# A change to a kernel

A Trainium2 kernel in raw Bass. Each change is traced through the code before it is run; then its result is given, and at the end why.

## The kernel

This version passes the check below. Parts that the changes do not touch are left out, as marked.

~~~python
from contextlib import ExitStack
import numpy as np
import concourse.bass as bass
from concourse import mybir
F32 = mybir.dt.float32
F16 = mybir.dt.float16
I32 = mybir.dt.int32
F32R = mybir.dt.float32r
ALU = mybir.AluOpType
ACT = mybir.ActivationFunctionType
AX = mybir.AxisListType
P = 128
BATCH, TOK, D = 4, 512, 256
CTX = 1601
KD = D // P
# ... lines 16 to 25 left out
E, H = 8, 1024
HT = H // P
TOP = (4, 2)
EPS = 1e-5
SCALE = 1.0 / float(np.sqrt(np.float32(D)))
BLOCK = 256
BT = BLOCK // P
NB = BATCH * TOK // BLOCK
M = NB * BT
SPARE = BATCH * TOK
ROWS = SPARE + BLOCK
ROW = D + E
STAGE = 1024
NSTAGE = 3
_COLS = [
    ("bq_c", KD), ("bv_s", KD), ("bq_s", KD), ("bk_c", KD), ("bv_c", KD), ("bg", KD),
    ("bq1", KD), ("bv1", KD), ("b1", E * HT), ("mixing", 2 * TT), ("gates", 4),
    ("lower", E * E), ("token", NT), ("spare", BT), ("gate_b", E), ("bk_s", KD), ("bk1", KD), ("router0", KD * E), ("router1", KD * E),
    ("bo", D), ("ident", P),
# ... lines 45 to 54 left out
class Queue:
    def __init__(self, sem):
        self.sem, self.steps, self.count = sem, [], 0
    def do(self, step, after=()):
        need = {}
        for sem, value in after:
            if value > need.get(sem.name, (None, 0))[1]:
                need[sem.name] = (sem, value)
        self.steps.append((step, list(need.values())))
        self.count += 1
        return (self.sem, self.count)
    def plain(self, step):
        self.steps.append(("plain", step))
    def only_if(self, register, above):
        self.steps.append(("if", register, above, self.count))
    def end_ifs(self):
        self.steps.append(("end", self.count))
    def last(self):
        return (self.sem, self.count)
# ... lines 74 to 76 left out
    def _emit(self, engine, passed, depth):
        while self.at < len(self.steps):
# ... lines 79 to 84 left out
            elif entry[0] == "if":
                _, register, above, count = entry
# ... lines 87 to 89 left out
                if end > count:
                    with engine.Else():
                        if count:
                            engine.wait_ge(self.sem, count)
                        engine.nop().then_inc(self.sem, end - count)
# ... lines 95 to 97 left out
            else:
                step, need = entry
                for sem, value in need:
                    if passed.get(sem.name, 0) < value:
                        engine.wait_ge(sem, value)
                        passed[sem.name] = value
                step(engine).then_inc(self.sem, 1)
class Loads:
    def __init__(self):
        self.steps, self.total = [], {}
    def do(self, dst, src, sem, after=()):
        self.total[sem.name] = self.total.get(sem.name, 0) + 16
        self.steps.append((dst, src, sem, list(after)))
        return (sem, self.total[sem.name])
    def emit(self, engine):
        passed = {}
        for dst, src, sem, after in self.steps:
            for s, value in after:
# ... lines 116 to 118 left out
            engine.dma_start(dst, src).then_inc(sem, 16)
# ... lines 120 to 122 left out
        self.ready, self.free = [], []
# ... lines 124 to 132 left out
class Ring:
    def __init__(self, bufs):
        self.bufs, self.n = bufs, 0
    def take(self):
        b = self.bufs[self.n % len(self.bufs)]
        self.n += 1
        return b
def build(nc, t, out):
    ctx = ExitStack()
    with ctx:
        def sem(name):
            return ctx.enter_context(nc.semaphore(name))
        pe, act, dve, pool = (Queue(sem(f"{n}_steps")) for n in ("pe", "act", "dve", "pool"))
        loads = Loads()
        engines = (pe, act, dve, pool)
        def sb(name, shape, dtype=F32, stack=ctx):
            return stack.enter_context(nc.sbuf_tensor(name, shape, dtype))
        def pair(name, shape, stack=ctx):
            hi, lo = sb(name + "_hi", shape, F32R, stack), sb(name + "_lo", shape, F32R, stack)
            whole = tuple(slice(None) for _ in shape)
# ... lines 153 to 156 left out
        b2 = sb("b2", [E, D])
        stage = sb("stage", [P, NSTAGE, STAGE])
# ... lines 159 to 161 left out
        half = sb("half_consts", [P, 3 * P + M], F16)
        before, ones, places, tiles_m = (half[:, i * P:i * P + n] for i, n in enumerate((P, P, P, M)))
# ... lines 164 to 191 left out
        norm_in, norm_out = Norm("norm_in"), Norm("norm_out")
        s_small, s_b2 = sem("small_in"), sem("b2_in")
        s_half = sem("half_in")
        s_x = [sem(f"x_in{b}") for b in range(3)]
        s_rows = [sem(f"rows_out{i}") for i in range(2)]
        s_acc = [sem(f"residual_out{i}") for i in range(2)]
        slots = Ring([Buf(stage[:, i, :]) for i in range(NSTAGE)])
        for i, s in enumerate(slots.bufs):
            s.sem = sem(f"stage{i}_in")
        def col(name, i=None, n=1):
            a, b = COL[name]
            return small[:, a:b] if i is None else small[:, a + i:a + i + n]
        ident = col("ident")
        t_small = loads.do(small[:, :], t["small"], s_small)
        rows_d = [nc.dram_tensor(f"rows{i}", (ROWS, ROW), F32, kind="Internal").ap() for i in range(2)]
        acc_d = [nc.dram_tensor("residual0", (ROWS, D), F32, kind="Internal").ap(), out]
        t_half, t_b2 = (s_half, 16), (s_b2, 16)
        def later_loads():
            loads.do(half[:, :], t["half"], s_half)
            loads.do(b2[:, :], t["b2"], s_b2)
            zeros = f32(turned.hi).rearrange("p k t -> p (k t)")[:, 0:BT * ROW].rearrange("p (t d) -> p t d", t=BT)
            t_zero = dve.do(lambda e: e.memset(zeros, 0.0))
            for i in range(2):
                for d, w, q in ((rows_d[i], ROW, s_rows[i]), (acc_d[i], D, s_acc[i])):
                    turned.free.append(loads.do(d[SPARE:ROWS, :].rearrange("(t p) d -> p t d", p=P), zeros[:, :, 0:w],
                                                q, [t_zero]))
        t_mh = pool.do(lambda e: e.memset(minus_half[:, :], -0.5))
        t_tanh = act.do(lambda e: e.activation(tanh_g[:, :], col("gates"), ACT.Tanh), [t_small])
        t_bg = dve.do(lambda e: e.tensor_scalar(half_bg[:, :], col("bg"), 0.5, None, ALU.mult), [t_small])
        t_bo = dve.do(lambda e: e.tensor_scalar(col("bo"), col("bo"), tanh_g[:, 1:2], None, ALU.mult), [t_tanh])
        t_sp = dve.do(lambda e: e.tensor_copy(small_p.hi, small[:, PAIRED[0]:PAIRED[1]]), [t_small])
        t_sp = dve.do(lambda e: e.tensor_tensor(small_p.lo, small[:, PAIRED[0]:PAIRED[1]], f32(small_p.hi),
                                                ALU.subtract), [t_sp])
        small_p.ready = [t_sp]
# ... lines 226 to 242 stand in the diff
            return mm
        def split(src, hi, lo, after, bias=None):
            if bias is None:
                a = act.do(lambda e: e.activation(hi, src, ACT.Copy), after)
                return dve.do(lambda e: e.tensor_tensor(lo, src, f32(hi), ALU.subtract), [a, *after])
            a = act.do(lambda e: e.activation(hi, src, ACT.Identity, bias=bias), after)
            return dve.do(lambda e: e.scalar_tensor_tensor(lo, src, bias, f32(hi), ALU.add, ALU.subtract), [a, *after])
        def norm_measure(nb, x, ready):
            for i in range(TT):
                v = dve.do(lambda e, i=i: e.bn_stats(nb.stats[:, i, :], x.ap[:, i, :]), [*ready, *nb.free])
            for i in range(TT):
                v = dve.do(lambda e, i=i: e.bn_aggr(nb.moments[:, i, :], nb.stats[:, i, :]), [v])
            v = dve.do(lambda e: e.tensor_scalar(nb.rstd[:, :], nb.moments[:, :, 1], EPS, None, ALU.add), [v])
            nb.ready = [pool.do(lambda e: e.tensor_tensor(nb.rstd[:, :], nb.rstd[:, :], minus_half[:, :], ALU.pow), [v, t_mh])]
        def norm_apply(nb, x):
            for i in range(TT):
                v1 = dve.do(lambda e, i=i: e.tensor_scalar(xn.ap[:, i, 0:D], x.ap[:, i, :], nb.moments[:, i, 0:1],
                                                           nb.rstd[:, i:i + 1], ALU.subtract, ALU.mult),
                            [*nb.ready, *x.ready, *xn.free])
            xn.ready, xn.free, nb.free = [v1], [], [v1]
        def norm_turn(dst, banks):
            made = []
            for k in range(KD):
                bank = banks.take()
                def turn(e, k=k, bank=bank):
                    for i in range(TT):
                        mm = e.transpose(bank.ap[:, i * P:(i + 1) * P], xn.ap[:, i, k * P:(k + 1) * P], ident)
                    return mm
                m = pe.do(turn, [*xn.ready, *bank.free])
                bank.free = [split(bank.ap, dst.hi[:, k, :], dst.lo[:, k, :], [m, *dst.free])]
                made += bank.free
            xn.free = [m]
            dst.ready, dst.free = made, []
        def barrier():
            return [q.last() for q in engines]
        class Operands:
            def __init__(self, layer, free):
                n = f"a{layer}_"
                self.layer, self.stack = layer, ExitStack()
                self.weights = pair(n + "weights", [P, t[f"aw{layer}"].shape[1]], self.stack)
                self.ctx_c = pair(n + "ctx_cols", [P, KD, CTXP], self.stack)
                self.ctx_r = pair(n + "ctx_rows", [P, CT, D], self.stack)
                for b in (self.weights, self.ctx_c, self.ctx_r):
# ... lines 286 to 308 stand in the diff
            st = ExitStack()
            two_way = layer == 0
            n = f"a{layer}_"
            gate_col = tanh_g[:, 2 * 0 + layer:2 * 0 + layer + 1]
            weights, ctx_c, ctx_r, w_ready = ops.weights, ops.ctx_c, ops.ctx_r, ops.w_ready
            xl = pair(n + "xl", [P, KD, TOK], st)
            y = None if two_way else pair(n + "y", [P, KD, TOK], st)
            s0, s1, s3, s4 = (pair(n + f"cols{i}", [P, KD, TOK], st) for i in range(4))
            s2 = turned
            probs = Ring([Buf(sb(n + f"probs{i}", [P, CTXP], F32, st)[:, :]) for i in range(2)])
            pt = Ring([pair(n + f"probs_t{i}", [P, TOK], st) for i in range(3)])
            pt_tail = pair(n + "probs_t_tail", [P, P], st)
            mixed = Ring([Buf(sb(n + f"mixed{i}", [P, D], F32, st)[:, :]) for i in range(2)])
            work = Buf(sb(n + "work", [P, KD, TOK], F32, st)[:, :, :])
            pc = Buf(sb(n + "pc", [P, TT, TOK], F32, st)[:, :, :]) if two_way else None
            xs_ = [Buf(sb(n + f"x{i}", [P, TT, D], F32, st)[:, :, :]) for i in range(2 if two_way else 3)]
            rrow = work.ap[0:1, 0, :]
            rcol = Buf(sb(n + "rcol", [P, TT], F32, st)[:, :])
            NS = 4
            cells = [[Buf(sb(n + f"cell{i}_{j}", [P, 2], F32, st)[:, :]) for j in range(NS)] for i in range(4)]
            top, nbias, sums, rinv = (Ring(c) for c in cells)
            everything = [xl, s0, s1, s3, s4, *xs_, work, rcol, *probs.bufs, *pt.bufs, pt_tail, *mixed.bufs]
            everything += [b for c in cells for b in c] + ([pc] if two_way else [y])
            for b in everything:
                b.free = list(start)
            s2.free = [*s2.free, *start]
            bank = [Buf(ps[:, i, :]) for i in range(8)]
            for b in bank:
                b.free = list(start)
            banks = Ring(bank[4:7])
            mix_bank = bank[7]
            score_banks = bank[:4]
            def wt(i, k, a=0, n=P):
                o = (i * KD + k) * D + a
                return weights.hi[:, o:o + n], weights.lo[:, o:o + n]
# ... lines 344 to 350 stand in the diff
                made = []
                for m in range(KD):
                    bk = banks.take()
                    def mms(e, m=m, bk=bk):
                        for k in range(KD):
                            mm = three(e, bk.ap, wt(w, k, m * P), (src.hi[:, k, :], src.lo[:, k, :]), k == 0, k == KD - 1)
                        return mm
                    p = pe.do(mms, [*w_ready[w // 2], *src.ready, *bk.free])
                    bk.free = [split(bk.ap, dst.hi[:, m, :], dst.lo[:, m, :], [p, *dst.free], bias and bias(m))]
                    made += bk.free
                src.free = [p]
                dst.ready, dst.free = made, []
                return p
            def query_bias(q, name):
                bk = banks.take()
                def mms(e):
                    for k in range(KD):
                        mm = three(e, bk.ap[0:1, :], pcol(name, k, 1), (q.hi[:, k, :], q.lo[:, k, :]), k == 0, k == KD - 1)
                    return mm
                p = pe.do(mms, [*small_p.ready, *q.ready, *bk.free])
                a = act.do(lambda e: e.activation(rrow, bk.ap[0:1, :], ACT.Copy), [p, *work.free])
                bk.free = [a]
                bk2 = banks.take()
                def turn(e):
                    for i in range(TT):
                        mm = e.transpose(bk2.ap[:, i:i + 1], rrow[:, i * P:(i + 1) * P], ident[0:1, 0:1])
                    return mm
                p2 = pe.do(turn, [a, *bk2.free])
                work.free = [p2]
                v = dve.do(lambda e: e.tensor_copy(rcol.ap, bk2.ap[:, 0:TT]), [p2, *rcol.free])
                bk2.free = [v]
                rcol.ready, rcol.free = [v], []
                return p
            class Tile:
# ... lines 385 to 420 left out
            groups = [list(range(a, min(a + TT, CT))) for a in range(0, CT, TT)]
            def turn_probs(o):
                o.turned = []
                for kts in groups:
# ... lines 425 to 434 left out
                    o.turned.append((kts, dst, w, dst.ready))
                o.p.free = [p]
            def mix(o):
                for kts, dst, w, ready in o.turned:
                    def mms(e, kts=kts, dst=dst, w=w):
                        for j, kt in enumerate(kts):
                            c = slice(j * P, (j + 1) * P)
                            mm = three(e, mix_bank.ap[:, 0:D], (dst.hi[0:w, c], dst.lo[0:w, c]),
# ... lines 443 to 451 left out
                a = act.do(lambda e: e.activation(o.mixed.ap, mix_bank.ap[:, 0:D], ACT.Copy, scale=o.rinv.ap[:, 0:1]),
# ... lines 453 to 469 left out
            def attend(g, dst, fill):
                tiles = []
                for i in range(TT + 2):
                    if 1 <= i <= TT:
                        turn_probs(tiles[i - 1])
                    if i < TT:
                        tiles.append(scores(i, g))
# ... lines 477 to 486 left out
            def load_x(b):
                xb = xs_[b % len(xs_)]
                src = x_d[b * TOK:(b + 1) * TOK, :].rearrange("(t p) d -> p t d", p=P)
                xb.ready, xb.free = [loads.do(xb.ap, src, s_x[b % len(xs_)], [*xb.free, *x_there])], []
# ... lines 491 to 504 left out
            fills = [[] for _ in range(SLOTS)]
            xb = load_x(0)
            to_load = []
            norm_measure(norm_in, xb, xb.ready)
            if two_way:
                ops.load_weights(0, act, dve)
                to_load = ops.context(0, act, dve)
# ... lines 512 to 517 left out
            if two_way:
                start_loads(1)
                ops.load_weights(WKC // 2, act, dve)
                fills[0] += [lambda: start_loads(2), lambda: start_loads(CTX_R - 2), later_loads]
                fills[1] += [lambda: ops.load_weights(WV // 2)]
                fills[2] += [lambda: ops.load_weights(WG // 2)]
            x_next = None
            for b in range(BATCH):
                more = b + 1 < BATCH
                def back_keys():
                    project(WKC, xl, s3, lambda m: col("bk_c", m))
                    made = []
                    for h in range(2):
                        bk = banks.take()
                        def mms(e, h=h, bk=bk):
                            for j in range(2):
                                c = slice((2 * h + j) * P, (2 * h + j + 1) * P)
                                for k in range(KD):
                                    mm = three(e, bk.ap[:, j * D:(j + 1) * D], (xl.hi[:, k, c], xl.lo[:, k, c]),
                                               wt(WVC, k, 0, D), k == 0 and j == 0, k == KD - 1)
                            return mm
                        p = pe.do(mms, [*w_ready[WVC // 2], *xl.ready, *bk.free])
                        bk.free = [split(bk.ap, s0.hi[:, h, :], s0.lo[:, h, :], [p, *s0.free])]
                        made += bk.free
                    s0.ready, s0.free, xl.free = made, [], [p]
# ... lines 543 to 548 left out
                if more:
# ... lines 550 to 552 left out
                    fills[TT - 1 if two_way else 0].append(next_x)
                    fills[TT].append(lambda: norm_measure(norm_in, x_next, x_next.ready))
                    fills[TT + 1].append(lambda: norm_apply(norm_in, x_next))
                    if not two_way:
                        to_load += ops.context(b + 1)
# ... lines 558 to 561 left out
                attend(gs[b % 2], s2, lambda i: [piece() for piece in fills[i]])
                fills = [[] for _ in range(SLOTS)]
                if more and two_way:
                    to_load += ops.context(b + 1)
                if two_way:
# ... lines 567 to 612 left out
                    def turn_pc(j):
# ... lines 614 to 621 left out
                        turned_pc.append((dst, p))
                    turn_pc(0)
                    turn_pc(1)
                    for j in range(TT):
                        dst = turned_pc[j][0]
                        def mms(e, j=j, dst=dst):
                            for m in range(KD):
                                o = (j % 2) * D + m * P
# ... lines 630 to 639 left out
                    made = []
                    for m in range(KD):
                        acc[m].free = [split(acc[m].ap, s3.hi[:, m, :], s3.lo[:, m, :], [p, *s3.free], col("bv_c", m))]
                        made += acc[m].free
                    s3.ready, s3.free = made, []
# ... lines 645 to 650 left out
                    made = []
                    gate_banks = [banks.take() for _ in range(KD)]
                    for src, f0 in ((s1, 0), (s3, KD)):
                        for m in range(KD):
                            bk = gate_banks[m]
                            def mms(e, m=m, bk=bk, src=src, f0=f0):
                                for k in range(KD):
                                    o = (WG * KD + f0 + k) * D + m * P
                                    mm = three(e, bk.ap, (weights.hi[:, o:o + P], weights.lo[:, o:o + P]),
                                               (src.hi[:, k, :], src.lo[:, k, :]), f0 + k == 0, f0 + k == 2 * KD - 1)
                                return mm
                            p = pe.do(mms, [*w_ready[WG // 2], *src.ready, *(bk.free if f0 == 0 else [])])
                            if f0:
# ... lines 664 to 667 left out
                                made.append(a)
                    t_gate = p
                    v = dve.do(lambda e: e.scalar_tensor_tensor(diff, work.ap, 1.0, diff, ALU.add, ALU.mult),
                               [*made, t_diff])
# ... lines 672 to 680 left out
                    for h in range(2):
                        bk = banks.take()
                        def turn(e, h=h, bk=bk):
                            for j in range(2):
                                c = slice((2 * h + j) * P, (2 * h + j + 1) * P)
                                for k in range(KD):
                                    o = j * D + k * P
# ... lines 688 to 698 left out
                else:
                    xl_b = xls[b % 2]
                    start_loads(1)
                    made = []
                    for m in range(KD):
# ... lines 704 to 708 left out
                        p = pe.do(mms, [*w_ready[WV // 2], *s2.ready, *bk.free])
# ... lines 710 to 715 left out
                        made.append(split(work.ap[:, m, :], y.hi[:, m, :], y.lo[:, m, :], [v, *y.free]))
                    s2.free = [p]
                    xl_b.free = [*xl_b.free, v]
                    work.free = made
                    y.ready, y.free = made, []
# ... lines 721 to 724 left out
                    def output(xb=xb):
                        for h in range(2):
                            bk = banks.take()
                            def mms(e, h=h, bk=bk):
                                for j in range(2):
                                    c = slice((2 * h + j) * P, (2 * h + j + 1) * P)
                                    for k in range(KD):
                                        mm = three(e, bk.ap[:, j * D:(j + 1) * D], (y.hi[:, k, c], y.lo[:, k, c]),
                                                   wt(WO, k, 0, D), k == 0 and j == 0, k == KD - 1)
                                return mm
                            p = pe.do(mms, [*w_ready[WO // 2], *y.ready, *bk.free])
# ... lines 736 to 744 left out
                pieces = route(layer, b, xb, banks)
# ... lines 746 to 752 left out
                if more:
                    for i in range(2):
                        fills[i].append(lambda: start_loads(1))
                    for i, piece in enumerate(pieces):
                        fills[i].append(piece)
                    xb = x_next
            if not two_way:
                pieces.pop(0)()
# ... lines 761 to 765 left out
        def route(layer, b, xb, banks):
# ... lines 767 to 769 left out
            def find_logits():
                norm_turn(turned, banks)
                bk = banks.take()
                def mms(e):
                    for k in range(KD):
                        mm = three(e, bk.ap[0:E, :], pcol(f"router{layer}", k * E, E),
# ... lines 776 to 781 left out
            def choose():
# ... lines 783 to 789 left out
                if layer == 0:
# ... lines 791 to 808 left out
                s["chosen"] = v = dve.do(lambda e: e.tensor_scalar(ch, rank[:, :, :], float(TOP[layer]), None, ALU.is_lt), [v])
# ... lines 810 to 815 left out
            def weigh():
                gate_col = tanh_g[:, 2 + layer:3 + layer]
                weights = xn.ap[:, :, D:ROW]
# ... lines 819 to 821 left out
                s["weights"] = dve.do(lambda e: e.scalar_tensor_tensor(
                    weights, logits[:, :, :], gate_col, total[:, :].unsqueeze(2).to_broadcast([P, TT, E]),
                    ALU.mult, ALU.mult), [v, t_tanh, *xn.ready])
                dst = rows_d[layer][b * TOK:(b + 1) * TOK, :].rearrange("(t p) d -> p t d", p=P)
                xn.free = [*xn.free, loads.do(dst, xn.ap, s_rows[layer], [s["weights"], *xn.ready])]
                if layer == 0:
# ... lines 828 to 853 left out
            def send_residual():
                dst = acc_d[layer][b * TOK:(b + 1) * TOK, :].rearrange("(t p) d -> p t d", p=P)
                xb.free = [loads.do(dst, xb.ap, s_acc[layer], xb.ready)]
            def turn_weights():
                bk = banks.take()
                def turn(e):
                    for i in range(TT):
                        mm = e.transpose(bk.ap[0:E, i * P:(i + 1) * P], xn.ap[:, i, D:ROW], ident)
                    return mm
                p = pe.do(turn, [s["weights"], *bk.free])
                xn.free.append(p)
                s["turned"] = act.do(lambda e: e.activation(logits_row, bk.ap[0:E, :], ACT.Copy), [p, *routed])
                bk.free = [s["turned"]]
            def add_biases():
                for h in range(2):
                    bk = banks.take()
                    def mms(e, h=h, bk=bk):
                        for j in range(2):
                            c = slice((2 * h + j) * P, (2 * h + j + 1) * P)
                            mm = e.matmul(bk.ap[:, j * D:(j + 1) * D], logits_row[:, c], b2[:, :],
# ... lines 874 to 904 left out
            def weigh_and_place():
                weigh()
                if layer == 1:
                    turn_weights()
                mark(0)
            def put_first():
                if layer == 1:
# ... lines 912 to 918 left out
            def put_rest():
                put(2)
                put(3)
            assert TT == 4
            return [find_logits, choose, weigh_and_place, put_first, put_second, put_rest]
        def finish_lists(banks):
            bk = banks.take()
            p = pe.do(lambda e: e.matmul(bk.ap[:, 0:E], ones, earlier[:, NT, :], start=True, stop=True,
                                         skip_group_check=True), [*routed, *bk.free])
            c = dve.do(lambda e: e.tensor_copy(counts_i[:, :], bk.ap[0:1, 0:E]), [p, *routed])
            bk.free = [c]
            spare = col("spare").unsqueeze(1).to_broadcast([P, E * NB, BT])
            ls = lists[:, :].rearrange("p (a t) -> p a t", t=BT)
            t_ = place3.rearrange("p (a t) -> p a t", t=BT)
            v = dve.do(lambda e: e.scalar_tensor_tensor(t_, ls, 0.0, spare, ALU.is_equal, ALU.mult), [*routed])
            v = dve.do(lambda e: e.scalar_tensor_tensor(list_i[:, :], lists[:, :], -1.0, place3, ALU.add, ALU.add), [v])
            return [v], [c]
        def experts(layer, start, pieces, bank, banks, prefetch):
            st = ExitStack()
            n = f"m{layer}_"
            gelu = (ACT.Gelu_apprx_tanh, ACT.Gelu)[layer]
            up_d, down_d = t[f"up{layer}"], t[f"down{layer}"]
            ups = [pair(n + f"up{i}", [P, KD, H], st) for i in range(2)]
            downs = [pair(n + f"down{i}", [P, HT, D], st) for i in range(2)]
            firsts, others = ([Buf(sb(n + f"{w}{i}", [P, BT, ROW], F32, st)[:, :, :]) for i in range(2)]
                              for w in ("first_block", "other_block"))
            for i in range(2):
                firsts[i].sem, others[i].sem = sem(n + f"first_in{i}"), sem(n + f"other_in{i}")
                firsts[i].count = 0
            xt = pair(n + "xt", [P, KD, BLOCK], st)
            act_out = Ring([Buf(sb(n + f"act_out{i}", [P, BLOCK], F32, st)[:, :]) for i in range(3)])
            hidden = [pair(n + f"hidden{f}", [P, BLOCK], st) for f in range(HT)]
            y = Buf(sb(n + "y", [P, BT, D], F32, st)[:, :, :])
            w_now, w_prev = (Buf(sb(n + f"w{i}", [P, BT], F32, st)[:, :]) for i in range(2))
# ... lines 953 to 976 stand in the diff
            list_ready, counts_ready = finish_lists(banks)
            s_add = sem(n + "added")
# ... lines 979 to 985 stand in the diff
                b.free = [*b.free, *start]
            def counters(e, r):
                for key in ("adds", "others0", "others1"):
                    r[key] = e.alloc_register(n + key)
                    e.reg_mov(r[key], 0)
            pool.plain(counters)
            def others_in(i):
                def step(e):
                    e.wait_ge(others[i].sem, e.snap(pool.registers[f"others{i}"]))
                    e.wait_ge(pool.sem, before_step)
                    return e.nop()
                before_step = pool.count
                return pool.do(step)
            def gather_done(e_, j):
                g = others[j % 2] if j else firsts[e_ % 2]
                g.ready = [others_in(j % 2) if j else (g.sem, g.count)]
                return g
            def gather(e_, j):
                g = others[j % 2] if j else firsts[e_ % 2]
                rows = [list_i[:, e_ * M + j * BT + i:e_ * M + j * BT + i + 1] for i in range(BT)]
                def step(e):
                    for i in range(BT):
                        e.indirect_dma_start(out=g.ap[:, i, :], out_offset=None, in_=rows_d[layer],
                                             in_offset=bass.IndirectOffsetOnAxis(ap=rows[i], axis=0)).then_inc(g.sem, 16)
                    if j:
                        r = pool.registers[f"others{j % 2}"]
                        e.reg_add(r, r, 16 * BT)
                    e.wait_ge(pool.sem, before_step)
                    return e.nop()
                landed = []
                if j and not (e_ == 0 and j <= 2):
                    landed = [others_in(j % 2)]
                before_step = pool.count
                pool.do(step, [*list_ready, rows_ready, *landed, *g.free])
                if j == 0:
                    g.count += 16 * BT
            def add_done():
                def step(e):
                    e.wait_ge(s_add, e.snap(pool.registers["adds"]))
                    e.wait_ge(pool.sem, before_step)
# ... lines 1026 to 1028 left out
            def add():
                def step(e):
                    for i in range(BT):
                        e.indirect_dma_start(out=acc_d[layer], out_offset=bass.IndirectOffsetOnAxis(ap=i_out.ap[:, i:i + 1], axis=0),
                                             in_=y.ap[:, i, :], in_offset=None, compute_op=ALU.add).then_inc(s_add, 16)
                    e.reg_add(pool.registers["adds"], pool.registers["adds"], 16 * BT)
                    e.wait_ge(pool.sem, before_step)
                    return e.nop()
                before_step = pool.count
                pool.do(step, [acc_ready, *y.ready, *i_out.ready])
            def now_is_before():
                w_prev.ready = [dve.do(lambda e: e.tensor_copy(w_prev.ap, w_now.ap), [*w_prev.free, *w_now.ready])]
                i_prev.ready = [dve.do(lambda e: e.tensor_copy(i_prev.ap, i_now.ap), [*i_prev.free, *i_now.ready])]
            def block_in(e_, j, g):
                now_is_before()
                v = dve.do(lambda e: e.tensor_copy(w_now.ap, g.ap[:, :, D + e_]), [*w_prev.ready, *g.ready])
                w_now.ready = [v]
                o = e_ * M + j * BT
                v2 = dve.do(lambda e: e.tensor_copy(i_now.ap, list_i[:, o:o + BT]), [*i_prev.ready, *list_ready])
                i_now.ready = [v2]
# ... lines 1049 to 1056 left out
                src = x_bank.ap.rearrange("p (k t) -> p k t", k=KD)
                x_bank.free = [split(src, xt.hi, xt.lo, [p, *xt.free])]
                xt.ready = x_bank.free
            def up(e_, f):
                u, bk, a_, hb = ups[e_ % 2], up_banks.take(), act_out.take(), hidden[f]
                fs = slice(f * P, (f + 1) * P)
                dst = bk.ap[:, 0:BLOCK]
                def mms(e):
                    for k in range(KD):
                        mm = three(e, dst, (u.hi[:, k, fs], u.lo[:, k, fs]), (xt.hi[:, k, :], xt.lo[:, k, :]),
                                   k == 0, k == KD - 1)
                    return mm
                p = pe.do(mms, [*u.ready, *xt.ready, *bk.free])
                bias = {} if layer == 0 else {"bias": col("b1", e_ * HT + f)}
                a = act.do(lambda e: e.activation(a_.ap, dst, gelu, **bias), [p, *a_.free])
                bk.free = [a]
                a2 = act.do(lambda e: e.activation(hb.hi, a_.ap, ACT.Copy), [a, *hb.free])
                v = dve.do(lambda e: e.tensor_tensor(hb.lo, a_.ap, f32(hb.hi), ALU.subtract), [a2, *hb.free])
                a_.free, hb.ready, xt.free, u.free = [v], [v], [p], [p]
            def down(e_, f):
                d, hb = downs[e_ % 2], hidden[f]
                def mms(e):
                    for i in range(BT):
                        mm = three(e, y_bank.ap[:, i * D:(i + 1) * D], (hb.hi[:, i * P:(i + 1) * P], hb.lo[:, i * P:(i + 1) * P]),
                                   (d.hi[:, f, :], d.lo[:, f, :]), f == 0 and i == 0, f == HT - 1)
                    return mm
                p = pe.do(mms, [*d.ready, *hb.ready, *y_bank.free])
                hb.free = d.free = y_bank.ready = [p]
            def block_out():
                for i in range(BT):
                    a = act.do(lambda e, i=i: e.activation(y.ap[:, i, :], y_bank.ap[:, i * D:(i + 1) * D], ACT.Copy,
                                                           scale=w_prev.ap[:, i:i + 1]),
                               [*y_bank.ready, *w_prev.ready, *y.free])
                v = dve.do(lambda e: e.tensor_copy(i_out.ap, i_prev.ap), [*i_prev.ready, *y.free])
                y_bank.free, w_prev.free, i_prev.free, y.ready, i_out.ready = [a], [a], [v], [a], [v]
            y.ready = [pool.do(lambda e: e.memset(y.ap, 0.0), y.free)]
            spare = col("spare")
            for b in (i_out, i_now):
                b.ready = [dve.do(lambda e, b=b: e.tensor_scalar(b.ap, spare, -1.0, None, ALU.add), [t_small, *b.free])]
            w_now.ready = [dve.do(lambda e: e.memset(w_now.ap, 0.0), w_now.free)]
            def get_counts(e, r):
                for sem_, value in counts_ready:
                    e.wait_ge(sem_, value)
                for e_ in range(E):
                    r[e_] = e.snap(e.value_load(counts_i[0:1, e_:e_ + 1], min_val=0, max_val=BATCH * TOK))
            for q in (pe, act, dve):
                q.plain(get_counts)
            gather(0, 0)
            add()
# ... lines 1106 to 1111 stand in the diff
                    if j:
                        for q in engines:
                            q.only_if(e_, BLOCK * j)
                    g = gather_done(e_, j)
                    if j + 1 < NB and not (e_ == 0 and j <= 1):
                        gather(e_, j + 1)
                    if j == 0 and e_ + 1 < E:
# ... lines 1119 to 1140 stand in the diff
                    q.end_ifs()
            y.free = [add_done()]
            now_is_before()
            for f in range(HT):
                down(E - 1, f)
            block_out()
# ... lines 1147 to 1160 stand in the diff
        block = ctx.enter_context(nc.Block())
        @block.sync
        def _(e):
            loads.emit(e)
            e.wait_ge(*done)
        @block.tensor
        def _(e):
            pe.emit(e)
        @block.scalar
        def _(e):
            act.emit(e)
        @block.vector
        def _(e):
            dve.emit(e)
        @block.gpsimd
        def _(e):
            pool.emit(e)
def columns(w):
    a, b = w.shape
    return w.reshape(a // P, P, b).transpose(1, 0, 2).reshape(P, -1)
def kernel(**inputs):
    import concourse.bacc as _bacc
    from concourse.bass_utils import run_bass_kernel_spmd as _run
    g = {k: np.asarray(v) for k, v in inputs.items()}
    a = {}
    a["x"] = g["x"].reshape(BATCH * TOK, D)
    ctx = g["ctx_1024"]
    padded = np.concatenate([ctx, np.repeat(ctx[:, -1:], CTXP - CTX, axis=1)], axis=1)
    a["ctx_cols"] = padded.transpose(0, 2, 1).reshape(BATCH, KD, P, CTXP).transpose(0, 2, 1, 3)
    rows = np.concatenate([ctx, np.repeat(ctx[:, -1:], CT * P - CTX, axis=1)], axis=1)
    a["ctx_rows"] = rows.reshape(BATCH, CT, P, D).transpose(0, 2, 1, 3)
    one = np.float32(1)
    pos = (np.arange(TOK, dtype=np.float32) + np.float32(0.5)) * np.float32(CTX / TOK) - np.float32(0.5)
    pos = np.clip(pos, np.float32(0), np.float32(CTX - 1))
    lo = np.floor(pos).astype(np.int32)
    hi = np.minimum(lo + 1, CTX - 1)
# ... lines 1197 to 1204 left out
    a["aw1"] = np.concatenate([columns(w) for w in (
# ... lines 1206 to 1224 left out
    a["small"] = np.concatenate([parts[n] for n, _ in _COLS], axis=1)
    a["half"] = np.concatenate([np.triu(np.ones((P, P)), 1), np.ones((P, P)), np.tile(np.arange(P), (P, 1)),
# ... lines 1227 to 1229 left out
    for name, v in a.items():
        v = np.ascontiguousarray(v)
        arrays[f"in_{name}"] = v
        handles[name] = nc.dram_tensor(f"in_{name}", v.shape, mybir.dt.from_np(v.dtype), kind="ExternalInput").ap()
    out = nc.dram_tensor("out_x", (ROWS, D), F32, kind="ExternalOutput").ap()
    build(nc, handles, out)
    r = _run(nc, [arrays], core_ids=[0])
    return r.results[0]["out_x"][:BATCH * TOK].reshape(BATCH, TOK, D)
~~~

## The check

Each version is built for the chip and then run in the instruction-level simulator with its race detector on. The run must end, and the outputs must be finite and agree with the reference within bounds. A version can fail by a data race, a semaphore race, a deadlock, NaN or inf, wrong values, a read of memory that it has not written, or a refusal by the build. The simulator fills memory that was never written with NaN and refuses most reads of bytes that still belong to an earlier tile.

## Change 1, to the kernel above

~~~diff
--- before.py
+++ after.py
@@ -226,17 +226,22 @@
         def pcol(name, i, n):
             a = COL[name][0] - PAIRED[0] + i
             return small_p.hi[:, a:a + n], small_p.lo[:, a:a + n]
-        def bring(src, n, hi, lo, after, first=dve, second=pool):
+        def fetch(src, n):
             slot = slots.take()
-            landed = loads.do(slot.ap[:, :n], src, slot.sem, slot.free)
+            slot.ready = [loads.do(slot.ap[:, :n], src, slot.sem, slot.free)]
+            return slot, n
+        def convert(piece, hi, lo, after, first=dve, second=pool):
+            slot, n = piece
             view = slot.ap[:, :n]
             if len(hi.shape) == 3:
                 view = view.rearrange("p (a b) -> p a b", a=hi.shape[1])
             copy = (lambda e: e.activation(hi, view, ACT.Copy)) if first is act else (lambda e: e.tensor_copy(hi, view))
-            made = first.do(copy, [landed, *after])
+            made = first.do(copy, [*slot.ready, *after])
             made = second.do(lambda e: e.tensor_tensor(lo, view, f32(hi), ALU.subtract), [made, *after])
             slot.free = [made]
             return made
+        def bring(src, n, hi, lo, after, first=dve, second=pool):
+            return convert(fetch(src, n), hi, lo, after, first, second)
         def three(e, dst, lhs, rhs, first, last):
             for n, (a, b) in enumerate(((lhs[0], rhs[0]), (lhs[0], rhs[1]), (lhs[1], rhs[0]))):
                 mm = e.matmul(dst, a, b, start=first and n == 0, stop=last and n == 2, skip_group_check=True)
@@ -286,23 +291,31 @@
                     b.free = list(free)
                 self.w_ready = {}
                 self.first = dve if layer == 0 else act
+            def fetch_weights(self, i, first=None, second=pool):
+                a, b = i * STAGE, (i + 1) * STAGE
+                w, piece = self.weights, fetch(t[f"aw{self.layer}"][:, i * STAGE:(i + 1) * STAGE], STAGE)
+                def rest():
+                    self.w_ready[i] = [convert(piece, w.hi[:, a:b], w.lo[:, a:b], w.free, first or self.first, second)]
+                return rest
             def load_weights(self, i, first=None, second=pool):
-                a, b = i * STAGE, (i + 1) * STAGE
-                w = self.weights
-                self.w_ready[i] = [bring(t[f"aw{self.layer}"][:, a:b], STAGE, w.hi[:, a:b], w.lo[:, a:b], w.free,
-                                         first or self.first, second)]
+                self.fetch_weights(i, first, second)()
             def context(self, b, first=None, other=pool):
                 c_, r_, first = self.ctx_c, self.ctx_r, first or self.first
                 def some_cols(k, h, second):
                     half = CTXP // 2
                     c = slice(h * half, (h + 1) * half)
-                    ready = bring(t["ctx_cols"][b, :, k, c], half, c_.hi[:, k, c], c_.lo[:, k, c], c_.free, first, second)
-                    c_.ready = [*c_.ready, ready] if (k, h) != (0, 0) else [ready]
+                    piece = fetch(t["ctx_cols"][b, :, k, c], half)
+                    def rest():
+                        ready = convert(piece, c_.hi[:, k, c], c_.lo[:, k, c], c_.free, first, second)
+                        c_.ready = [*c_.ready, ready] if (k, h) != (0, 0) else [ready]
+                    return rest
                 def some_rows(a, second):
                     m = min(TT, CT - a)
-                    ready = bring(t["ctx_rows"][b, :, a:a + m, :], m * D, r_.hi[:, a:a + m, :],
-                                  r_.lo[:, a:a + m, :], r_.free, first, second)
-                    r_.ready = [*r_.ready, ready] if a else [ready]
+                    piece = fetch(t["ctx_rows"][b, :, a:a + m, :], m * D)
+                    def rest():
+                        ready = convert(piece, r_.hi[:, a:a + m, :], r_.lo[:, a:a + m, :], r_.free, first, second)
+                        r_.ready = [*r_.ready, ready] if a else [ready]
+                    return rest
                 return ([lambda k=k, h=h: some_cols(k, h, (pool, other)[h]) for k in range(KD) for h in range(2)]
                         + [lambda a=a: some_rows(a, (pool, other)[a // TT % 2]) for a in range(0, CT, TT)])
         def attention(layer, ops, start, x_d, x_there):
@@ -344,7 +357,7 @@
             def start_loads(number):
                 for _ in range(number):
                     if to_load:
-                        to_load.pop(0)()
+                        to_load.pop(0)()()
             def load_sel(b, which):
                 s4.ready = [bring(t["ctx_picked"][b, which], KD * TOK, s4.hi, s4.lo, s4.free)]
             def project(w, src, dst, bias, ready=None):
@@ -953,24 +966,29 @@
             i_now, i_prev, i_out = (Buf(sb(n + f"i{i}", [P, BT], I32, st)[:, :]) for i in range(3))
             more_slots = [Buf(sb(n + f"stage{i}", [P, STAGE], F32, st)[:, :]) for i in range(1 if prefetch else 3)]
             for i, b in enumerate(more_slots):
-                b.sem, b.free = sem(n + f"stage{i}_in"), list(start)
-            own_slots, slots.bufs = slots.bufs, slots.bufs + more_slots
+                b.sem = sem(n + f"stage{i}_in")
             def free_memory(*bufs):
                 for b in bufs:
                     b.free = list(start)
             free_memory(*ups, *downs)
-            def load_expert(e_, piece, first=dve, second=dve):
-                u, d = ups[e_ % 2], downs[e_ % 2]
+            def fetch_expert(e_, piece):
+                h = HT // 2
                 if piece < KD:
-                    src = up_d[e_].rearrange("(k p) f -> p k f", p=P)[:, piece, :]
-                    u.ready = [bring(src, H, u.hi[:, piece, :], u.lo[:, piece, :], u.free, first)]
+                    return fetch(up_d[e_].rearrange("(k p) f -> p k f", p=P)[:, piece, :], H)
+                a = (piece - KD) * h
+                return fetch(down_d[e_].rearrange("(f p) d -> p f d", p=P)[:, a:a + h, :], h * D)
+            def convert_expert(e_, piece, fetched, first=dve, second=dve):
+                u, d, h = ups[e_ % 2], downs[e_ % 2], HT // 2
+                if piece < KD:
+                    u.ready = [convert(fetched, u.hi[:, piece, :], u.lo[:, piece, :], u.free, first, pool)]
                 else:
-                    h = HT // 2
                     a = (piece - KD) * h
-                    src = down_d[e_].rearrange("(f p) d -> p f d", p=P)[:, a:a + h, :]
-                    d.ready = [bring(src, h * D, d.hi[:, a:a + h, :], d.lo[:, a:a + h, :], d.free, first, second)]
+                    d.ready = [convert(fetched, d.hi[:, a:a + h, :], d.lo[:, a:a + h, :], d.free, first, second)]
+            quarters = [fetch_expert(0, piece) for piece in range(NSTAGE)]
             for piece in range(4):
-                load_expert(0, piece, act, pool)
+                convert_expert(0, piece, quarters[piece], act, pool)
+                if len(quarters) < 4:
+                    quarters.append(fetch_expert(0, len(quarters)))
                 pieces.pop(0)()
             while pieces:
                 pieces.pop(0)()
@@ -979,7 +997,8 @@
             rows_ready = (s_rows[layer], loads.total[s_rows[layer].name])
             acc_ready = (s_acc[layer], loads.total[s_acc[layer].name])
             start = [*start, *barrier(), rows_ready, acc_ready]
-            free_memory(*firsts, *others, xt, *act_out.bufs, *hidden, y, w_now, w_prev, i_now, i_prev, i_out)
+            own_slots, slots.bufs = slots.bufs, slots.bufs + more_slots
+            free_memory(*more_slots, *firsts, *others, xt, *act_out.bufs, *hidden, y, w_now, w_prev, i_now, i_prev, i_out)
             up_banks = Ring(bank[0:5])
             x_bank, y_bank = bank[5], bank[6]
             for b in bank:
@@ -1106,6 +1125,7 @@
             gather(0, 1)
             gather(0, 2)
             pool.plain(get_counts)
+            fetched = []
             for e_ in range(E):
                 for j in range(NB):
                     first = e_ == 0 and j == 0
@@ -1119,22 +1139,29 @@
                         gather(e_ + 1, 0)
                     y.free = [add_done()]
                     block_in(e_, j, g)
-                    ups_, downs_ = list(range(HT)), list(range(HT))
+                    downs_ = [] if first else list(range(HT))
                     before_e = e_ if j else e_ - 1
-                    if not first:
-                        for _ in range(3):
-                            down(before_e, downs_.pop(0))
-                    for _ in range(HT):
-                        f = ups_.pop(0)
+                    next_weights = j == 0 and e_ + 1 < E
+                    if next_weights:
+                        quarters = [fetch_expert(e_ + 1, piece) for piece in range(2)]
+                    for f in downs_[:3]:
+                        down(before_e, f)
+                    downs_ = downs_[3:]
+                    for f in range(HT):
                         up(e_, f)
-                        if not first and downs_:
+                        if downs_:
                             down(before_e, downs_.pop(0))
                             if not downs_:
                                 block_out()
-                        if j == 0 and e_ + 1 < E and f in (0, 2, 4, 5):
-                            load_expert(e_ + 1, (0, 2, 4, 5).index(f))
-                        if j == 0 and e_ and f >= HT - 2 and prefetch:
-                            prefetch.pop(0)()
+                        if j == 0 and f < 2 and fetched:
+                            fetched.pop(0)()
+                        if next_weights:
+                            if 0 < f <= 2:
+                                quarters.append(fetch_expert(e_ + 1, f + 1))
+                            if f in (3, 4, 5, 6):
+                                convert_expert(e_ + 1, f - 3, quarters[f - 3])
+                            if f == HT - 1:
+                                fetched = [prefetch.pop(0)() for _ in range(min(2, len(prefetch)))]
                     if not first:
                         add()
                 for q in engines:
@@ -1147,14 +1174,13 @@
             add()
             t_done = add_done()
             routed[:] = [t_done, t_done]
-            for load in prefetch:
-                load()
+            assert not prefetch
             slots.bufs = own_slots
             st.close()
             return t_done
         routed_0 = attention(0, Operands(0, []), [], t["x"], [])
         ops_1 = Operands(1, routed_0[0])
-        ahead = [lambda i=i: ops_1.load_weights(i, dve, dve) for i in range(t["aw1"].shape[1] // STAGE)]
+        ahead = [lambda i=i: ops_1.fetch_weights(i, dve, dve) for i in range(t["aw1"].shape[1] // STAGE)]
         done = experts(0, *routed_0, [*ahead, *ops_1.context(0, dve, dve)])
         routed_1 = attention(1, ops_1, barrier(), acc_d[0], [done])
         done = experts(1, *routed_1, [])
~~~

### Trace

1. Hunks in order.
- `bring` becomes `fetch` (takes a slot, issues the DMA, sets `slot.ready`) plus `convert` (copy, subtract, sets `slot.free`). `stage` slots and their semaphores.
- `Operands`: `fetch_weights` returns `rest`. `some_cols` and `some_rows` fetch, then return `rest`.
- `start_loads`: a second call, `()()`.
- `experts` prologue: three pieces of expert 0 fetched first, the fourth inside the loop. `more_slots` join the ring later, with a later `free`.
- Main loop: fetches before the downs and at f = 1, 2; converts at f = 3..6; two prefetch fetches at f = 7, converted at f = 0, 1 of the next expert.
- Tail: `assert not prefetch`; `ahead` uses `fetch_weights`.
No tensor shape, PSUM bank or allocation changes.

2. The central hazard. `fetch` waits on `slot.free`, but only `convert` renews it with `slot.free = [made]`. If a slot is taken again before its convert is recorded, the DMA overwrites unread data and `slot.ready` is replaced. So the question is whether outstanding fetches ever exceed the ring, and whether converts follow fetch order.

3. Attention and `load_weights`: `self.fetch_weights(i, first, second)()` and `to_load.pop(0)()()` convert at once, leaving zero outstanding. `ops.context` yields lambdas returning `rest`, so two calls fit. `load_sel` still uses `bring`. Other users of `to_load` would be in left-out lines.

4. Prologue, ring of 3 (`NSTAGE = 3`): `quarters = [fetch_expert(0, piece) for piece in range(NSTAGE)]` makes 3 outstanding, slots s, s+1, s+2. At piece 0, convert frees s; `len(quarters) < 4` holds, and piece 3 takes s again with the new `slot.free`. At pieces 1, 2, 3 the length is 4, so nothing more is fetched. The converts run 0, 1, 2, 3, and piece 3 reads s with its second `ready` value. Zero remain outstanding.

5. Ring change: `slots.bufs = slots.bufs + more_slots` comes after those converts. Modulus goes from 3 to 4 in layer 0 (prefetch present) and to 6 in layer 1. `n` keeps its value, so the ring may resume at any slot; with none outstanding, each slot's own `free` is correct. The new slots get `free_memory(*more_slots, ...)`, whose `start` now includes `barrier()`. That covers everything queued earlier, including the last routing pieces, so bytes reused from closed tensors are ordered.

6. Layer 0, e_ = 0, j = 0. `fetched` is empty. Q0, Q1 before the loop (2 outstanding); f = 1 fetches piece 2 (3), f = 2 piece 3 (4). The ring has 4. f = 3..6 convert 0..3 (0 left). f = 7 fetches A, B, into the slots of Q0, Q1, already freed at f = 3, 4.

7. e_ = 1, j = 0. A, B outstanding; Q0, Q1 go to the slots of the old Q2, Q3, freed at f = 5, 6: 4 outstanding, exactly full. f = 0 runs `fetched.pop(0)()`, which converts A. f = 1 converts B first, then fetches piece 2 into A's slot; f = 2 fetches piece 3 into B's slot. Maximum 4 again. f = 3..6 drain, f = 7 refills two. The trip repeats through e_ = 6 as long as `prefetch` holds pieces, FIFO throughout. At e_ = 7 `next_weights` is false; any leftover `fetched` would be converted at f = 0, 1, and no new fetch is made. Nothing is outstanding when `slots.bufs = own_slots` runs.

8. Layer 1: `prefetch` is `[]`, so `fetched` is always empty and at most 4 of 6 slots are busy.

9. Can `assert not prefetch` fire? Two per expert for e_ = 0..6 gives 14. `context` gives 4 column pieces and, with 13 row tiles in steps of 4 (CTX 1601 over 128), 4 row pieces: 8. That leaves 6 for `ahead`, i.e. 12 matrices of 512 columns. The assembly of `aw1` is left out; printed layer-1 uses are a few matrices such as WV and WO, so 6 pieces seems ample, though the width is not shown.

10. Overwriting expert weights. `downs[(e_ + 1) % 2]` is the buffer of expert e_ - 1, whose last downs run inside e_, j = 0. Downs 0..2 go before the loop, then one after each `up`: f = 0 → 3, 1 → 4, 2 → 5, 3 → 6, 4 → 7. The down converts are pieces 2, 3 at f = 5, 6, hence recorded after down 7, and `d.free` is read inside `convert_expert` at that time, so it is the last down's count. Had conversion of piece 2 fallen at f = 3 it would have raced; it does not. The up pieces at f = 3, 4 write `ups[(e_ + 1) % 2]`, last read by ups of e_ - 1, and wait on that `u.free`.

11. Engine arguments: up pieces use `first, pool`, matching the old default `second=pool`; down pieces keep `first, second`. In the prologue act and pool serve both kinds. The GpSimd operands are SBUF stage, hi and lo; no PSUM is touched.

12. Conditional steps. All fetches and converts need j == 0, while `only_if` is recorded only for j > 0 and `q.end_ifs()` closes before the next expert. So a load on the sync engine never waits on a conversion skipped at run time; skipped branches add their counts through `engine.nop().then_inc`.

13. Deadlock? The sync engine issues loads in recorded order. Every `after` names a step already recorded, and each engine queue runs in recorded order. For example fetch A waits on convert Q0's pool subtract, recorded at f = 3, which waits on a DVE copy and Q0's earlier DMA. No load waits on a later load. Pool's `add_done` before it waits for adds pool issued earlier.

14. Semaphores: the Trainium skill's DMA page states that two in-flight DMAs sharing one semaphore can satisfy a wait with partial data. Each slot has its own `sem`, and a refill waits for the subtract, which waited for the copy, which waited for the full earlier count. One DMA is therefore in flight per slot semaphore.

15. First reads of prefetched operands: `w_ready[i]`, `c_.ready` and `r_.ready` are set in `rest`, in FIFO order, so `(k, h) == (0, 0)` and `a == 0` still reset first. All run before `attention(1, ...)` is recorded. `some_cols` binds `c`, `half` and `piece` per call, and `fetch_weights` binds `a`, `b`, `w`, so late binding is not an issue.

16. Weighing: no fault follows from the printed lines. The riskiest access is the refill at e_ ≥ 1, f = 1, with the ring full; `fetched.pop(0)()` standing before the `quarters.append` closes it. The remaining doubt is the unseen width of `aw1` against the assert. The forecast is a pass.

Verdict before the run: it passes the check (chance of passing: 90 in 100).

### Result

The version passed the check.

## Why change 1 passed

A near version failed with a data race:

~~~text
RaceCondition: Single-core race (core 0)
READ(a0_x1) without proper synchronization with prior op WRITE(m0_stage0) that updates m0_stage0_in to 16, but this READ only waited on m0_stage0_in >= 0. The prior op is SDMA packets on HWDGE queue of SP (qSPDynamicHW) engines 0,1,2,3,4,5,6,7,8,9,10,11,12,13,14,15 (#64 on engine 0).
Prior Instruction I-167 :  SP DMACopy wait:S[pool_steps]>=51 out=[dt.float32@m0_stage0_set:[[1024, 128], [256, 4], [1, 256]]] in=[dt.float32@in_down0_set+131072:[[256, 128], [32768, 4], [1, 256]]] queue=qSPDynamicHW mode=Copy oob_is_err=True cce_op=AluOpType.bypass single_packet=False ant_dge_precooked=True  update:S[m0_stage0_in]+=16
[cut]
~~~

From that version to this one:

~~~diff
--- before.py
+++ after.py
@@ -967,6 +967,5 @@
             more_slots = [Buf(sb(n + f"stage{i}", [P, STAGE], F32, st)[:, :]) for i in range(1 if prefetch else 3)]
             for i, b in enumerate(more_slots):
-                b.sem, b.free = sem(n + f"stage{i}_in"), list(start)
-            own_slots, slots.bufs = slots.bufs, slots.bufs + more_slots
+                b.sem = sem(n + f"stage{i}_in")
             def free_memory(*bufs):
                 for b in bufs:
@@ -986,7 +985,9 @@
                     a = (piece - KD) * h
                     d.ready = [convert(fetched, d.hi[:, a:a + h, :], d.lo[:, a:a + h, :], d.free, first, second)]
-            quarters = [fetch_expert(0, piece) for piece in range(4)]
+            quarters = [fetch_expert(0, piece) for piece in range(NSTAGE)]
             for piece in range(4):
                 convert_expert(0, piece, quarters[piece], act, pool)
+                if len(quarters) < 4:
+                    quarters.append(fetch_expert(0, len(quarters)))
                 pieces.pop(0)()
             while pieces:
@@ -997,5 +998,6 @@
             acc_ready = (s_acc[layer], loads.total[s_acc[layer].name])
             start = [*start, *barrier(), rows_ready, acc_ready]
-            free_memory(*firsts, *others, xt, *act_out.bufs, *hidden, y, w_now, w_prev, i_now, i_prev, i_out)
+            own_slots, slots.bufs = slots.bufs, slots.bufs + more_slots
+            free_memory(*more_slots, *firsts, *others, xt, *act_out.bufs, *hidden, y, w_now, w_prev, i_now, i_prev, i_out)
             up_banks = Ring(bank[0:5])
             x_bank, y_bank = bank[5], bank[6]
~~~

The easiest place to break is the extra stage slot of `experts`. `m0_stage0` takes memory that attention used, and the last batch's `xs_[b % len(xs_)]` (b = 3, two buffers) is `a0_x1`, which the message shows being read after that slot's DMA wrote it.

The near version put `m0_stage0` in the ring at once, with `list(start)` as its `free`, and fetched four pieces before any `pieces.pop(0)()`. The message shows the down-half DMA (`in_down0_set+131072`, so piece 3) going to `m0_stage0` with `pool_steps` >= 51 as its one printed wait. A wait list made before the pieces are recorded cannot name their reads. The message does not name the reader; likely it is `norm_apply` of the last batch, whose `tensor_scalar` reads `x.ap[:, i, :]`.

Here `range(NSTAGE)` fetches three pieces into the three old slots, and piece 3 reuses the slot that piece 0's convert frees. The new slot joins after `while pieces:`, and `free_memory(*more_slots, ...)` gives it `start = [*start, *barrier(), rows_ready, acc_ready]`. `barrier()` covers the four engine queues. `acc_ready` covers the residual DMAs.

The rule comes from the code and the message: a reused buffer's wait list must be made after its last reader is recorded, unless something else orders the buffer's new write after that reader. The main loop also holds: at most four pieces sit in the four slots (six in layer 1), converted in fetch order.

On a chip. No chip run of this version is shown, and a pass in the simulator leaves that open.

The trace in hindsight. Step 5 decided it, with step 4 for piece 3, but step 5 gave part of the reason. Its "covers everything queued earlier", if said of `barrier()`, is false: that returns the last step of the four engine queues, and the residual and row DMAs are covered by `acc_ready` and `rows_ready`.

Step 10's "Had conversion of piece 2 fallen at f = 3 it would have raced" is false. Piece 2 has a = 0 and h = 4, so it writes `d` blocks 0 to 3, and down 3 is already recorded at f = 0.

Step 16 called the refill at f = 1 riskiest; the near run points to the extra slot. Its "with the ring full" is also false: A is converted at f = 0, and piece 2 takes A's slot, so the order of `fetched.pop(0)()` and `quarters.append` inside f = 1 is not what makes that refill safe. Step 9 rested on the left-out width of `aw1`; the pass settles that the assert held.

To carry over. When a change fetches into a new ring slot earlier, check that the slot's wait list is made after the last reader of the memory it reuses is recorded, DMA reads included, since a barrier over the engine queues does not cover those that no queued step has waited for.
